# A change to a kernel

A Trainium2 kernel in raw Bass. Each change is traced through the code before it is run; then its result is given, and at the end why.

## The inputs

From the reference program:

~~~python
kernel_name = 'mk_cond_seq_d4_seqx_r4_3467d0'
~~~

The reference program's inputs, by name, type and shape:

~~~text
x: float32 [16, 256, 256]
cond_256: float32 [16, 64]
L0_cond_attn_gamma_w: float32 [256, 64]
L0_cond_attn_beta_w: float32 [256, 64]
L0_cond_W_q: float32 [256, 256]
L0_cond_W_k: float32 [256, 256]
L0_cond_W_v: float32 [256, 256]
L0_cond_W_o: float32 [256, 256]
L0_cond_attn_alpha_w: float32 [256, 64]
L0_cond_ffn_gamma_w: float32 [256, 64]
L0_cond_ffn_beta_w: float32 [256, 64]
L0_cond_gate_w: float32 [1024, 256]
L0_cond_hidden_w: float32 [1024, 256]
L0_cond_out_w: float32 [256, 1024]
L0_cond_out_b: float32 [256]
L0_cond_ffn_alpha_w: float32 [256, 64]
L1_cond_norm_w: float32 [256, 64]
L1_cond_up_w: float32 [2048, 256]
L1_cond_down_w: float32 [256, 1024]
L2_cond_Wd: float32 [128, 256]
L2_cond_bd: float32 [128]
L2_cond_Wu: float32 [256, 128]
L2_cond_bu: float32 [256]
L2_cond_Wdd: float32 [32768, 64]
L2_cond_bdd: float32 [32768]
L2_cond_Wdu: float32 [32768, 64]
L2_cond_bdu: float32 [32768]
L3_cond_weight: float32 [256]
L3_cond_bias: float32 [256]
L3_cond_lin_w: float32 [256, 64]
L3_cond_lin_b: float32 [256]
~~~

## The kernel

This version passes the check below. Parts that the changes do not touch are left out, as marked.

~~~python
from contextlib import ExitStack
import concourse.bass as bass
from concourse import mybir
F32 = mybir.dt.float32
F32R = mybir.dt.float32r
BF16 = mybir.dt.bfloat16
ALU = mybir.AluOpType
ACT = mybir.ActivationFunctionType
AX_X = mybir.AxisListType.X
P = 128
NB, T, D = 16, 256, 256
C = 64
DC = D // P
TT = T // P
H, DH = 16, 16
NPAIR = H // 2
F = 1024
# ... lines 18 to 29 left out
class Batch:
    def __init__(self, i, off=0):
        self.i, self.off = i, off
    def of(self, mul, add=0):
        return self.i * mul + (self.off * mul + add)
    def follows(self):
        return not isinstance(self.i, int) or self.i + self.off > 0
class Count:
    def __init__(self, sem, per=1):
        self.sem, self.per = sem, per
    def at(self, batch, k=None, back=0):
        return batch.of(self.per, (self.per if k is None else k) - back * self.per)
def known(eng, value):
    if not isinstance(value, int):
        eng.compute_val(value)
    return value
def build(nc, xT, condT, w_cond, w_qkvT, w_oT, w_ghT, w_outT, out_b, w_upT, w_downT,
          w_hyper, head_rows, adapt_w, adapt_b, bd, bu, ln_w, ln_b, lin_b, ident_in, out):
    with ExitStack() as ctx:
        def sb(name, shape, dt=F32, stack=ctx):
            return stack.enter_context(nc.sbuf_tensor(name, shape, dt))
        def sem(name, per=1):
            return Count(ctx.enter_context(nc.semaphore(name)), per)
        bank = [ctx.enter_context(nc.psum_tensor(f"bank{i}", [P, 512], F32)) for i in range(8)]
# ... lines 54 to 56 left out
        k_dram = nc.dram_tensor("k_dram", [H * DH, 2, T], F32, kind="Internal").ap()
# ... lines 58 to 67 left out
        cond_w = w_early[0:C, 0, :]
        w_down = w_early[:, 1, :]
# ... lines 70 to 73 left out
        up_lo = sb("up_lo", [P, DC, 2 * F], F32R)
        down = sb("down", [P, FC, D], BF16)
# ... lines 76 to 78 left out
        mean_w = sb("mean_w", [P, P])
        down_scale = sb("down_scale", [P, 1])
# ... lines 81 to 86 left out
        x_in = sb("x_in", [P, DC, T])
        x_res = sb("x_res", [P, DC, T])
        x1 = sb("x1", [P, DC, T])
        par_a1 = sb("par_a1", [P, 2, DC])
        par_a2 = sb("par_a2", [P, 3, DC])
        h1 = sb("h1", [P, DC, T])
        y1 = sb("y1", [P, T])
        k_stack = sb("k_stack", [P, H, T], F32R)
# ... lines 95 to 99 left out
        v_aug = sb("v_aug", [P, TT, H, 2 * DH])
# ... lines 101 to 115 left out
        with ExitStack() as st:
# ... lines 117 to 123 left out
            w_abs, w_mean, w_rec = (w_stats[:, i:i + 1] for i in range(3))
            ones = sb("ones", [P, P], stack=st)
# ... lines 126 to 139 left out
        raw = [(w_ghT[0:P, :], gh_hi[:, 0, :], gh_lo[:, 0, :]),
               (w_ghT[P:D, :], gh_hi[:, 1, :], gh_lo[:, 1, :]),
# ... lines 142 to 144 left out
               (w_upT[P:D, :], up_hi[:, 1, :], up_lo[:, 1, :])]
# ... lines 146 to 158 left out
        act_u = sb("act_u", [P, TT, F])
# ... lines 160 to 163 left out
        q_int = sb("q_int", [P, F], BF16)
        q_T = sb("q_T", [P, TT, FC, P], BF16)
        mlp_y = sb("mlp_y", [P, TT, D])
        x3 = sb("x3", [P, DC, T])
        adapt = sb("adapt", [P, 512])
        adapt_h = sb("adapt_h", [P, T])
        xc = sb("xc", [P, DC, T])
        sq4 = adapt[:].rearrange("p (c t) -> p c t", c=DC)
# ... lines 172 to 177 stand in the diff
        n2_act, n2_pe, n2_dve, n2_hi = sem("n2_act", DC + 2), sem("n2_pe"), sem("n2_dve", 7), sem("n2_hi")
        n3_act, n3_pe, n3_dve, n3_hi, n3_lo = sem("n3_act", 3), sem("n3_pe"), sem("n3_dve", 4), sem("n3_hi", DC), sem("n3_lo", DC)
        n4_act, n4_pe, n4_dve = sem("n4_act", 2), sem("n4_pe", 2), sem("n4_dve", 5)
        q_mm, k_mm, v_mm = sem("q_mm"), sem("k_mm"), sem("v_mm", TT)
# ... lines 182 to 194 left out
                                                     sem("x4_dve", 2))
        y4_ln, x5_pool = sem("y4_ln"), sem("x5_pool", 4)
        t_qT, t_down, t_y, t_yT, t_x3, t_ad, t_adh, t_au, t_mean, t_xc, t_sq, t_var, t_ln, t_guess, t_mul = (
            sem(n) for n in ("t_qT", "t_down", "t_y", "t_yT", "t_x3", "t_ad", "t_adh", "t_au", "t_mean", "t_xc", "t_sq", "t_var",
# ... lines 199 to 205 stand in the diff
        par_ready = sem("par_ready")
        tanh_act, table, ternary, abs_mm = sem("tanh_act"), sem("table"), sem("ternary"), sem("abs_mm")
        w_hi, w_lo = sem("w_hi"), sem("w_lo")
# ... lines 209 to 211 left out
        TABLE = 9 + 3 * DC
# ... lines 213 to 215 left out
        def rows(t):
            return t.rearrange("(c p) t -> p c t", p=P)
        def bat(b):
            return b.of(1)
        def batch_of(tensor, b):
            return tensor[bass.ds(bat(b), 1)].rearrange("o a b -> (o a) b")
        def cond_of(b, first, last):
            return cond_dram[:, bass.ds(bat(b), 1), first * DC:(last + 1) * DC].rearrange("p o k -> p (o k)")
# ... lines 224 to 229 stand in the diff
            run(Batch(2), Batch(1), Batch(0), Batch(3))
            with eng.Fori(3, NB - 1) as i:
                run(Batch(i), Batch(i, -1), Batch(i, -2), Batch(i, 1))
            run(Batch(NB - 1), Batch(NB - 2), Batch(NB - 3), None)
            drain(Batch(NB - 1), Batch(NB - 2))
        def maxima(c):
            return range(0, 3) if c == 0 else range(2 * c + 1, 2 * c + 3)
        def half(t):
            return slice(t * P, (t + 1) * P)
        def starts(b):
            return b is not None and not b.follows()
        with nc.Block() as block:
            @block.sync
            def _(sp):
                def load_x(b):
                    if b.follows():
                        sp.wait_ge(n1_dve.sem, n1_dve.at(b, back=1))
                    sp.dma_start(x_in[:], rows(batch_of(xT, b))).then_inc(x_in_dma.sem, 16)
                    sp.dma_start(par_a1[:].rearrange("p k c -> p (k c)"),
                                 cond_of(b, A_GAMMA, A_BETA)).then_inc(x_in_dma.sem, 16)
                def write_qk(b):
                    for x, dram in enumerate((q_dram, k_dram)):
# ... lines 252 to 259 stand in the diff
                                     qk_split[:, x].rearrange("p t l n -> p t (l n)").bitcast(F32)).then_inc(qk_dram_w.sem, 16)
                def stack_qk(b):
                    if b.follows():
                        sp.wait_ge(s_mm.sem, s_mm.at(b, back=1))
                    for a in range(2):
                        sp.dma_start(q_stack[64 * a + 63:64 * a + 64, :, :].bitcast(F32), zero_row).then_inc(stack_dma.sem, 16)
                    sp.wait_ge(qk_dram_w.sem, qk_dram_w.at(b))
                    for a in range(2):
                        even = slice(64 * a, 64 * a + 32, 2)
                        odd = slice(64 * a + 1, 64 * a + 32, 2)
                        third = slice(64 * a + 32, 64 * a + 64, 2)
# ... lines 271 to 284 stand in the diff
                        par_value = known(sp, n2_dve.at(b, back=1))
                        sp.wait_ge(x1_dve.sem, res_value)
                        sp.wait_ge(n2_dve.sem, par_value)
                    sp.dma_start(x_res[:], rows(batch_of(xT, b))).then_inc(x_res_dma.sem, 16)
                    sp.dma_start(par_a2[:].rearrange("p k c -> p (k c)"),
                                 cond_of(b, NEG_ALPHA, F_BETA)).then_inc(x_res_dma.sem, 16)
                def run(a, f, g, nxt):
# ... lines 292 to 300 left out
                    if g:
# ... lines 302 to 305 left out
                        else:
                            adapt_value = known(sp, au_mm.at(g, back=1))
                            par_value = known(sp, x5_pool.at(g, back=1))
# ... lines 309 to 314 left out
                        sp.dma_start(adapt[:, 256:512],
                                     delta_dram[:, bass.ds(g.of(1, NB), 1), :][0:P // 2]
                                     .rearrange("m o (q n) -> m (o q) n", n=D)).then_inc(adapt_dma.sem, 16)
                        sp.dma_start(par_g[:], cond_of(g, OFFSET, OFFSET))\
                            .then_inc(adapt_dma.sem, 16)
                    if a:
                        row_value = known(sp, max_row.at(a))
                        mm_value = known(sp, max_mm.at(a))
# ... lines 323 to 335 left out
                    if g:
                        sp.wait_ge(x5_pool.sem, x5_pool.at(g))
                        sp.dma_start(rows(batch_of(out, g)), xc[:]).then_inc(out_dma.sem, 16)
                def load_adapter(b):
# ... lines 340 to 345 left out
                    sp.dma_start(adapt[:, 256:512],
                                 delta_dram[:, bass.ds(b.of(1, NB), 1), :][0:P // 2]
                                 .rearrange("m o (q n) -> m (o q) n", n=D)).then_inc(adapt_dma.sem, 16)
                    sp.dma_start(par_g[:], cond_of(b, OFFSET, OFFSET))\
                        .then_inc(adapt_dma.sem, 16)
                def drain(f, g):
# ... lines 352 to 356 left out
                    sp.dma_start(rows(batch_of(out, g)), xc[:]).then_inc(out_dma.sem, 16)
                    load_adapter(f)
                    for t in range(TT):
                        sp.wait_ge(t_out.sem, DC * (t + 1))
                        sp.dma_start(rows(batch_of(out, f))[:, :, half(t)], xc[:, :, half(t)]).then_inc(out_dma.sem, 16)
                for c in range(DC):
                    sp.dma_start(x_in[:, c, :], rows(batch_of(xT, Batch(0)))[:, c, :]).then_inc(x_in_dma.sem, 16)
# ... lines 364 to 371 stand in the diff
                sp.wait_ge(init_dve.sem, 4)
                for a in range(2):
                    sp.dma_start(k_stack[64 * a + 63:64 * a + 64].rearrange("r (m a) n -> r a m n", a=2)[:, a].bitcast(F32),
                                 one_row).then_inc(init_dma.sem, 16)
                sp.dma_start(w_down.rearrange("p (c n) -> p c n", n=D), w_downT.rearrange("(c p) n -> p c n", p=P))\
                    .then_inc(down_in.sem, 16)
# ... lines 378 to 386 stand in the diff
                sp.wait_ge(table.sem, TABLE - 1)
                sp.dma_start(cond_dram,
                             par_t[:].rearrange("p b k c -> p b (k c)")).then_inc(cond_out.sem, 16)
                sp.wait_ge(cond_out.sem, 16)
                write_qk(Batch(1))
                whole(sp, run, drain)
                sp.wait_ge(out_dma.sem, 16 * (NB + 1))
            @block.gpsimd
            def _(pool):
                def layer_out(b):
# ... lines 397 to 402 left out
                    for c in range(DC):
                        pool.tensor_scalar(xc[:, c, :], xc[:, c, :], neg_w2[:, c:c + 1], par_g[:, c:c + 1], ALU.mult, ALU.add)\
                            .then_inc(x5_pool.sem, 1)
                def sum_a(b):
                    pool.wait_ge(n1_act.sem, n1_act.at(b, 1))
                    pool.tensor_tensor(h1[:, 0, :], h1[:, 0, :], h1[:, 1, :], ALU.add).then_inc(n1_sum.sem, 1)
                def sum_g(b):
                    pool.wait_ge(n3_act.sem, n3_act.at(b, 1))
                    pool.tensor_tensor(sq3[:, 0, :], sq3[:, 0, :], sq3[:, 1, :], ALU.add).then_inc(n3_sum.sem, 1)
                def sum_x(b):
                    pool.wait_ge(x4_dve.sem, x4_dve.at(b))
                    pool.tensor_tensor(adapt_h[:], x3[:, 0, :], x3[:, 1, :], ALU.add).then_inc(n4_sum.sem, 1)
                def sum_square_x(b):
                    pool.wait_ge(n4_act.sem, n4_act.at(b, 1))
                    pool.tensor_tensor(sq4[:, 0, :], sq4[:, 0, :], sq4[:, 1, :], ALU.add).then_inc(n4_sum.sem, 1)
                def low_part(n, quarters=range(4)):
                    _, hi, lo = raw[n]
                    pool.wait_ge(w_hi.sem, n + 1)
                    for q in quarters:
                        part = slice(512 * q, 512 * (q + 1))
                        pool.tensor_tensor(lo[:, part], w_raw[:, n, part], hi[:, part].bitcast(F32), ALU.subtract)\
                            .then_inc(w_lo.sem, 1)
                def run(a, f, g, nxt):
# ... lines 426 to 444 left out
                    if g:
                        if starts(g):
                            pool.wait_ge(table.sem, TABLE)
# ... lines 448 to 450 left out
                        pool.tensor_tensor(adapt[:], adapt[:], adapt_base[:], ALU.add).then_inc(adapt_w_ready.sem, 1)
# ... lines 452 to 457 left out
                def adapter_weights(b):
                    pool.wait_ge(adapt_dma.sem, adapt_dma.at(b))
                    pool.tensor_tensor(adapt[:], adapt[:], adapt_base[:], ALU.add).then_inc(adapt_w_ready.sem, 1)
# ... lines 461 to 470 left out
                def hyper_load(n):
                    if n >= 4:
                        pool.wait_ge(hyper_mm.sem, n - 3 if n < EARLY else n - 1)
# ... lines 474 to 480 stand in the diff
                low_part(1)
                pool.wait_ge(max_dma.sem, max_dma.at(Batch(0)))
# ... lines 483 to 489 stand in the diff
            @block.tensor
            def _(pe):
                def mean(at, src):
                    for c in range(DC):
                        mm = pe.matmul(at, mean_w[:], src[:, c, :], start=(c == 0), stop=(c == DC - 1))
                    return mm
                def mean_of_sum(at, total):
                    return pe.matmul(at, mean_w[:], total, start=True, stop=True)
                def norm_a(b, summed=False):
                    pe.wait_ge(n1_act.sem, n1_act.at(b, 1))
                    if summed:
                        pe.wait_ge(n1_sum.sem, n1_sum.at(b, back=2))
                        mean_of_sum(bank[4][:, 0:T], h1[:, 0, :]).then_inc(n1_pe.sem, 1)
                    else:
                        mean(bank[4][:, 0:T], h1).then_inc(n1_pe.sem, 1)
                def project_qk(b, only=(0, 1), second=False):
                    pe.wait_ge(n1_dve.sem, n1_dve.at(b))
# ... lines 507 to 510 left out
                    for x, done in ((0, q_mm), (1, k_mm)):
                        if x not in only:
                            continue
                        for t in range(2):
                            for c in range(DC):
                                mm = pe.matmul(halves(x)[:, t, :], w_qkv[:, c, x * D + t * P:x * D + (t + 1) * P], h1[:, c, :],
                                               start=(c == 0), stop=(c == DC - 1))
                        mm.then_inc(done.sem, 1)
                def project_v(b, t):
                    pe.wait_ge(n1_dve.sem, n1_dve.at(b))
                    if t == 0 and b.follows():
                        pe.wait_ge(o_dve.sem, o_dve.at(b, 5, back=1))
                    for c in range(DC):
                        mm = pe.matmul(halves(2)[:, t, :], h1[:, c, t * P:(t + 1) * P], w_qkv[:, c, 2 * D:3 * D],
                                       start=(c == 0), stop=(c == DC - 1))
                    mm.then_inc(v_mm.sem, 1)
# ... lines 527 to 533 stand in the diff
                    if n == 1:
                        pe.wait_ge(qk_lo.sem, qk_lo.at(split, 2))
                    if n == 2:
                        pe.wait_ge(v_ready.sem, v_ready.at(b))
                    if n >= 3:
                        pe.wait_ge(max_red.sem, max_red.at(b, n - 2))
                    pe.matmul(bank[n % 3][:], q_stack[:, pair, qt * P:(qt + 1) * P],
                              k_stack[:, 2 * pair:2 * pair + 2, :], start=True, stop=True).then_inc(max_mm.sem, 1)
# ... lines 542 to 546 left out
                def scores(b, h, nxt=None):
# ... lines 548 to 552 left out
                    if h == 6 and nxt:
                        pe.wait_ge(n1_dve.sem, n1_dve.at(nxt, 4))
                    for k in range(TT):
                        mm = pe.matmul(halves(SCORE_BANKS[h])[:, k, :], k_stack[:, h, k * P:(k + 1) * P], q_stack[:, h // 2, :],
# ... lines 557 to 574 left out
                def norm_f(b):
                    if b.follows():
                        pe.wait_ge(g_dve.sem, g_dve.at(b, back=1))
                    for c in range(DC):
                        pe.wait_ge(n2_act.sem, n2_act.at(b, c + 1))
                        mm = pe.matmul(bank[4][:, 0:T], mean_w[:], h2[:, c, :], start=(c == 0), stop=(c == DC - 1))
                    mm.then_inc(n2_pe.sem, 1)
                def gate(b, c):
# ... lines 583 to 588 left out
                    for x in range(2):
                        n = 0
                        for w, h in ((gh_hi, h2_hi), (gh_lo, h2_hi), (gh_hi, h2_lo)):
                            for d in range(DC):
                                mm = pe.matmul(at[:, x, :], w[:, d, x * F + c * P:x * F + (c + 1) * P], h[:, d, :],
# ... lines 594 to 608 left out
                def drain_norm_g(b):
                    pe.wait_ge(n3_act.sem, n3_act.at(b, 1))
                    for t in range(TT):
                        for c in range(DC):
                            mm = pe.matmul(bank[3][:, t:t + 1], sq3[:, c, t * P:(t + 1) * P], mean_w[:, 0:1],
# ... lines 614 to 621 left out
                def norm_g(b, g=None):
# ... lines 623 to 627 left out
                    for t in range(TT):
                        mm = pe.matmul(bank[7][:, t:t + 1], sq3[:, 0, t * P:(t + 1) * P], mean_w[:, 0:1], start=True, stop=True)
# ... lines 630 to 702 left out
                def run(a, f, g, nxt):
                    if starts(f):
                        pe.wait_ge(abs_mm.sem, 1)
                        pe.wait_ge(ternary.sem, TERNARY)
# ... lines 707 to 709 left out
                        pe.wait_ge(small_in.sem, 16 * 6)
                    for c in range(FC + 2):
# ... lines 712 to 720 left out
                        if a and c == FC - 1:
                            if starts(a):
                                pe.wait_ge(small_in.sem, 16 * 6)
                            max_turn(a)
                        if nxt and f and c == FC:
                            pe.wait_ge(g_dve.sem, g_dve.at(f, 7))
                            norm_a(nxt, summed=True)
# ... lines 728 to 731 left out
                        if a and c == FC - 2:
                            max_scores(a, 15)
                        if starts(a) and c in (6, 8, 9):
# ... lines 735 to 742 stand in the diff
                    if a:
                        for h in range(3, 5):
                            scores(a, h)
# ... lines 746 to 771 left out
                    if a:
                        if starts(a):
                            pe.wait_ge(wo_in.sem, 16)
# ... lines 775 to 795 left out
                def tail_down(t):
                    pe.wait_ge(t_qT.sem, t + 1)
                    for c in range(FC):
                        mm = pe.matmul(bank[DOWN[t]][:, 0:D], q_T[:, t, c, :], down[:, c, :], start=(c == 0), stop=(c == FC - 1))
# ... lines 800 to 824 left out
                def drain(f, g):
# ... lines 826 to 856 left out
                    tail_adapter_down(f, 1)
                    tail_mean(0)
                    tail_adapter_up(1)
# ... lines 860 to 866 stand in the diff
                        for c in range(DC):
                            mm = pe.matmul(to[:, (m * DC + c) * NB:(m * DC + c + 1) * NB],
                                           cond_w[:, m * D + c * P:m * D + (c + 1) * P], cond_t[0:C, 0:NB],
                                           start=True, stop=True)
# ... lines 871 to 886 stand in the diff
                def square(dst, src, count):
                    act.activation(dst, src, ACT.Square).then_inc(count.sem, 1)
                def guess(y, bank_n, eps, count, b, k):
# ... lines 890 to 900 stand in the diff
                        act.wait_ge(n1_dve.sem, n1_dve.at(b, back=1))
                    guess(y1, 4, eps_rms, n1_act, b, 2)
                def split_qk(b, second=False):
                    if second:
                        act.wait_ge(qk_dram_w.sem, qk_dram_w.at(b, back=1))
# ... lines 906 to 910 left out
                def copy_v(b):
                    act.wait_ge(v_mm.sem, v_mm.at(b))
                    to = v_aug[:].rearrange("p k h w -> p (k h) w").rearrange("p (c a j) w -> p c a j w", a=2, j=4)
                    at = bank[2][:].rearrange("p (c a j r) -> p c a j r", a=2, j=4, r=DH)
                    for a in range(2):
                        act.activation(to[:, :, a, :, DH * a:DH * (a + 1)], at[:, :, a], ACT.Copy).then_inc(v_ready.sem, 1)
# ... lines 917 to 921 left out
                def exps(b, h):
                    act.wait_ge(s_mm.sem, s_mm.at(b, h + 1))
                    if h == 0:
                        act.wait_ge(qk_dram_w.sem, qk_dram_w.at(b if b.follows() else Batch(1)))
                    if h >= SLOTS:
                        act.wait_ge(pv_mm.sem, pv_mm.at(b, (h - SLOTS) // 4 + 1))
                    act.activation(probs[:, h % SLOTS], halves(SCORE_BANKS[h]), ACT.Exp, scale=float(H / D) ** 0.5).then_inc(s_exp.sem, 1)
# ... lines 929 to 933 left out
                def square_f(b):
# ... lines 935 to 937 left out
                    for c in range(DC):
                        act.wait_ge(x1_dve.sem, x1_dve.at(b, c + 1))
                        square(h2[:, c, :], x1[:, c, :], n2_act)
# ... lines 941 to 948 left out
                def bias_x1(b):
                    act.wait_ge(n2_dve.sem, n2_dve.at(b, 4))
                    act.wait_ge(par_f_dma.sem, par_f_dma.at(b))
                    for c in range(DC):
                        act.activation(x1[:, c, :], x1[:, c, :], ACT.Identity, bias=par_f[:, 1, c:c + 1]).then_inc(x1_bias.sem, 1)
# ... lines 954 to 963 left out
                def square_g(b):
# ... lines 965 to 967 left out
                    square(sq3[:], x2_new[:], n3_act)
# ... lines 969 to 995 left out
                def square_x(b):
                    act.wait_ge(n4_dve.sem, n4_dve.at(b, 2))
                    square(sq4, xc[:], n4_act)
# ... lines 999 to 1012 left out
                def raw_load(n):
                    src, dst = raw[n][0], w_raw[:, n, :]
                    if len(src.shape) == 3:
                        dst = dst.rearrange("p (c n) -> p c n", n=D)
                    act.dma_start(dst, src).then_inc(raw_in[n].sem, 16)
                def high_part(n):
                    act.wait_ge(raw_in[n].sem, 16)
                    if n >= 3:
                        act.wait_ge(cond_mm.sem, 2)
                        act.wait_ge(ternary.sem, TERNARY)
                    act.activation(raw[n][1], w_raw[:, n, :], ACT.Copy).then_inc(w_hi.sem, 1)
                def run(a, f, g, nxt):
# ... lines 1025 to 1028 left out
                    for c in range(FC + 1):
# ... lines 1030 to 1035 left out
                        if nxt and f and c == 1:
                            square_a(nxt)
# ... lines 1038 to 1044 left out
                    if nxt and f:
                        guess_a(nxt)
# ... lines 1047 to 1076 left out
                    if f:
                        guess_g(f)
                    if g:
                        guess_x(g)
# ... lines 1081 to 1087 stand in the diff
                        for s in range(4):
                            act.wait_ge(hyper_out[s].sem, 16 * NHY // 4)
                    if f:
                        act.preload_act_table_set("gelu_and_others")
# ... lines 1092 to 1145 left out
                act.wait_ge(x_in_dma.sem, 32)
                square(h1[:], x_in[:], n1_act)
                act.wait_ge(consts.sem, 4)
                guess_a(Batch(0))
                act.wait_ge(qkv_in.sem, 16)
                raw_load(0)
                raw_load(1)
# ... lines 1153 to 1166 stand in the diff
                whole(act, run, drain)
            @block.vector
            def _(dve):
                def newton(b, y, n, eps, count, k, to=None):
                    v = bank[n][:, 0:T]
                    dve.scalar_tensor_tensor(v, v, eps, y[:], ALU.add, ALU.mult).then_inc(count.sem, 1)
                    dve.wait_ge(count.sem, count.at(b, k + 1))
                    dve.tensor_tensor(v, v, y[:], ALU.mult).then_inc(count.sem, 1)
                    dve.wait_ge(count.sem, count.at(b, k + 2))
                    to = y[:] if to is None else to
                    dve.scalar_tensor_tensor(to, v, 3.0, y[:], ALU.subtract, ALU.mult).then_inc(count.sem, 1)
# ... lines 1178 to 1187 stand in the diff
                        dve.tensor_scalar(h1[:, c, :], h1[:, c, :], par_a1[:, 0, c:c + 1], par_a1[:, 1, c:c + 1],
                                          ALU.mult, ALU.add).then_inc(n1_dve.sem, 1)
                def low_qk(b, only=(0, 1)):
                    for x in only:
# ... lines 1192 to 1194 left out
                def row_max(b, n):
# ... lines 1196 to 1200 left out
                    dve.tensor_reduce(neg_max[:, qt, :, pair:pair + 1].rearrange("p a o -> p (a o)"), halves(n % 3), AX_X, ALU.max,
                                      negate=True).then_inc(max_red.sem, 1)
                def normalise(b, u, between=None):
                    k = 8 * u
                    even, odd = rows_of[:, 0:1], rows_of[:, 1:2]
# ... lines 1206 to 1212 left out
                    dve.tensor_scalar(den_raw[:], tile[:, 0, :], odd, None, ALU.mult).then_inc(o_dve.sem, 1)
                    dve.wait_ge(o_dve.sem, o_dve.at(b, k + 1))
                    dve.scalar_tensor_tensor(den_raw[:], tile[:, 1, :], even, den_raw[:], ALU.mult, ALU.add).then_inc(o_dve.sem, 1)
                    dve.wait_ge(o_dve.sem, o_dve.at(b, k + 2))
                    dve.tensor_copy(idle, eps_rms)
                    dve.stream_shuffle(den[:], den_raw[:], [(DH + i) % 32 for i in range(32)]).then_inc(o_dve.sem, 1)
                    dve.tensor_scalar(num, tile[:, 0, :], even, None, ALU.mult).then_inc(o_dve.sem, 1)
                    dve.wait_ge(o_dve.sem, o_dve.at(b, k + 4))
                    dve.scalar_tensor_tensor(num, tile[:, 1, :], odd, num, ALU.mult, ALU.add).then_inc(o_dve.sem, 1)
# ... lines 1222 to 1232 left out
                def residual_1(b, chunks=range(DC)):
# ... lines 1234 to 1236 left out
                    for c in chunks:
                        dve.wait_ge(wo_mm.sem, wo_mm.at(b, c + 1))
                        dve.scalar_tensor_tensor(x1[:, c, :], bank[WO_BANKS[c]][:, 0:T], par_a2[:, 0, c:c + 1], x_res[:, c, :],
                                                 ALU.mult, ALU.add).then_inc(x1_dve.sem, 1)
                def norm_f(b):
                    dve.wait_ge(n2_act.sem, n2_act.at(b))
                    newton(b, y2, 4, EPS_RMS, n2_dve, 0, to=bank[4][:, 0:T])
                def scaled_f(b):
                    dve.tensor_tensor(h2[:], x1[:], wide(bank[4][:, 0:T]), ALU.mult).then_inc(n2_dve.sem, 1)
                    dve.wait_ge(n2_dve.sem, n2_dve.at(b, 4))
                    for c in range(DC):
                        dve.tensor_scalar(h2[:, c, :], h2[:, c, :], par_a2[:, 1, c:c + 1], par_a2[:, 2, c:c + 1],
                                          ALU.mult, ALU.add).then_inc(n2_dve.sem, 1)
# ... lines 1250 to 1260 left out
                def residual_2(b):
# ... lines 1262 to 1267 left out
                    for c in range(DC):
                        dve.scalar_tensor_tensor(x2_new[:, c, :], halves(3)[:, c, :], par_f[:, 0, c:c + 1], x1[:, c, :],
                                                 ALU.mult, ALU.add).then_inc(x2_dve.sem, 1)
                def norm_g(b, at=7):
                    v = bank[at][:, 0:TT]
                    dve.wait_ge(n3_act.sem, n3_act.at(b))
                    dve.scalar_tensor_tensor(v, v, EPS_RMS, y3[:], ALU.add, ALU.mult).then_inc(n3_dve.sem, 1)
# ... lines 1275 to 1294 left out
                def quantise_max(b, t):
                    dve.wait_ge(u_dve.sem, u_dve.at(b, UC * t + UC))
                    m = slice(t, t + 1)
                    dve.tensor_reduce(q_max[:, m], act_u[:, t], AX_X, ALU.max, apply_absolute_value=True).then_inc(q_dve.sem, 1)
                def quantise_factors(b, t):
                    m, k = slice(t, t + 1), 7 * t
# ... lines 1301 to 1305 left out
                    dve.reciprocal(q_scale[:, m], q_clip[:, m]).then_inc(q_dve.sem, 1)
                    dve.tensor_scalar(q_back[:, m], q_clip[:, m], down_scale[:], 1.0 / 127.0, ALU.mult, ALU.mult)\
# ... lines 1308 to 1310 left out
                def quantise_round(b, t):
                    m, k = slice(t, t + 1), 7 * t
                    dve.wait_ge(q_dve.sem, q_dve.at(b, k + 5))
                    dve.tensor_scalar(act_u[:, t], act_u[:, t], q_scale[:, m], MAGIC, ALU.mult, ALU.add).then_inc(q_dve.sem, 1)
# ... lines 1315 to 1335 left out
                def residual_3(b):
# ... lines 1337 to 1340 left out
                    dve.tensor_tensor(x3[:], halves(6), x2[:], ALU.add).then_inc(x3_dve.sem, 1)
                def relu(b):
# ... lines 1343 to 1345 left out
                    dve.tensor_scalar(adapt_h[:], bank[7][:, 0:T], bd_c[:], 0.0, ALU.add, ALU.max).then_inc(ad_h.sem, 1)
                def residual_4(b):
                    dve.wait_ge(au_mm.sem, au_mm.at(b))
                    for c in range(DC):
                        dve.scalar_tensor_tensor(x3[:, c, :], halves(6)[:, c, :], bu_c[:, c:c + 1], x3[:, c, :], ALU.add, ALU.add)\
# ... lines 1351 to 1360 left out
                    newton(b, y4, 6, EPS_LN, n4_dve, 2)
                def hyper_evict(n):
                    dve.wait_ge(hyper_mm.sem, n + 1)
# ... lines 1364 to 1369 stand in the diff
                    for n in range(4):
                        part = slice(512 * n, 512 * (n + 1))
                        dve.wait_ge(ternary.sem, 4 + 3 * n)
                        dve.tensor_scalar(w_part[:], w_down[:, part], w_rec, MAGIC, ALU.mult, ALU.add).then_inc(ternary.sem, 1)
                        dve.wait_ge(ternary.sem, 5 + 3 * n)
                        dve.tensor_scalar(w_part[:], w_part[:], MAGIC, 1.0, ALU.subtract, ALU.min).then_inc(ternary.sem, 1)
                        dve.wait_ge(ternary.sem, 6 + 3 * n)
                        dve.tensor_scalar(down_all[:, part], w_part[:], -1.0, None, ALU.max).then_inc(ternary.sem, 1)
                def run(a, f, g, nxt):
                    if starts(f):
                        dve.wait_ge(consts.sem, 6)
                        dve.wait_ge(ternary.sem, TERNARY)
# ... lines 1382 to 1397 left out
                    if nxt and f:
                        norm_a(nxt)
                    if g:
                        scaled_y(g)
                    if nxt and f:
                        scaled_a(nxt)
# ... lines 1404 to 1442 left out
                def tail_qT(t):
                    dve.wait_ge(qT_mm.sem, qT_mm.at(Batch(NB - 1), t + 1))
                    dve.tensor_scalar(q_T[:, t].rearrange("p c n -> p (c n)"), bank[TURN[t]][:].bitcast(BF16), -128.0, None, ALU.max)\
                        .then_inc(t_qT.sem, 1)
                def tail_y(t):
                    dve.wait_ge(t_down.sem, t + 1)
                    dve.tensor_scalar(mlp_y[:, t, :], bank[DOWN[t]][:, 0:D], q_back[:, t:t + 1], None, ALU.mult).then_inc(t_y.sem, 1)
                def tail_x3(t):
                    dve.wait_ge(t_yT.sem, t + 1)
                    dve.tensor_tensor(x3[:, :, half(t)], bank[TURN[t]][:, 0:D].rearrange("p (c n) -> p c n", n=P),
                                      x2_new[:, :, half(t)], ALU.add).then_inc(t_x3.sem, 1)
                def tail_relu(t):
                    dve.wait_ge(t_ad.sem, t + 1)
                    dve.tensor_scalar(adapt_h[:, half(t)], bank[DOWN[t]][:, 0:P], bd_c[:], 0.0, ALU.add, ALU.max)\
                        .then_inc(t_adh.sem, 1)
                def tail_x4(t):
                    dve.wait_ge(t_au.sem, t + 1)
                    for c in range(DC):
                        dve.scalar_tensor_tensor(x3[:, c, half(t)], bank[TURN[t]][:, c * P:(c + 1) * P], bu_c[:, c:c + 1],
                                                 x3[:, c, half(t)], ALU.add, ALU.add).then_inc(t_x4.sem, 1)
# ... lines 1463 to 1469 left out
                def tail_norm(t):
                    v, y = bank[TURN[t]][:, 0:P], y4[:, half(t)]
                    dve.wait_ge(t_guess.sem, t + 1)
                    dve.scalar_tensor_tensor(v, v, EPS_LN, y, ALU.add, ALU.mult).then_inc(t_newton.sem, 1)
# ... lines 1474 to 1528 left out
                dve.memset(mean_w[:], 1.0 / D).then_inc(consts.sem, 1)
                dve.memset(ones[:], 1.0).then_inc(consts.sem, 1)
                dve.memset(eps_rms, EPS_RMS).then_inc(consts.sem, 1)
                dve.memset(eps_ln, EPS_LN).then_inc(consts.sem, 1)
                dve.memset(q_stack[:].bitcast(F32), 0.0).then_inc(init_dve.sem, 1)
                dve.memset(zero_row, 0.0).then_inc(init_dve.sem, 1)
                dve.memset(one_row, 1.0).then_inc(init_dve.sem, 1)
                dve.memset(v_aug[:], 1.0).then_inc(init_dve.sem, 1)
# ... lines 1537 to 1553 stand in the diff
                dve.tensor_scalar(par[:, NEG_ALPHA], src[:, 2], -1.0, None, ALU.mult).then_inc(table.sem, 1)
                dve.tensor_scalar(par[:, F_GAMMA], src[:, 3], -0.5, None, ALU.mult).then_inc(table.sem, 1)
                dve.tensor_copy(par[:, F_BETA], src[:, 4]).then_inc(table.sem, 1)
                dve.tensor_scalar(par[:, L1_SCALE], src[:, 6], 1.0, None, ALU.add).then_inc(table.sem, 1)
                dve.tensor_copy(par[:, F_ALPHA], src[:, 5]).then_inc(table.sem, 1)
                for c in range(DC):
                    dve.tensor_scalar(tanh_t[:, c, :], tanh_t[:, c, :], ln_b_c[:, c:c + 1], ln_w_c[:, c:c + 1],
                                      ALU.add, ALU.mult).then_inc(table.sem, 1)
                dve.wait_ge(table.sem, 7 + DC)
                for c in range(DC):
                    dve.tensor_scalar(par[:, ALPHA_B, c, :], par[:, F_ALPHA, c, :], out_b_c[:, c:c + 1], None,
                                      ALU.mult).then_inc(table.sem, 1)
                    dve.tensor_scalar(par[:, OFFSET, c, :], tanh_t[:, c, :], ln_b_c[:, c:c + 1], None, ALU.add)\
                        .then_inc(table.sem, 1)
                dve.wait_ge(table.sem, 7 + 3 * DC)
                dve.tensor_copy(par_t[:].rearrange("p b k c -> p k c b"), par[:]).then_inc(table.sem, 1)
                dve.wait_ge(small_in.sem, 16 * 6)
                dve.wait_ge(table.sem, TABLE - 1)
                dve.scalar_tensor_tensor(adapt_base[:], adapt_bias[:], 0.1, adapt_base[:], ALU.mult, ALU.add)\
# ... lines 1573 to 1589 stand in the diff
def kernel(**inputs):
    import numpy as np
    import concourse.bacc as bacc
    from concourse.bass_utils import run_bass_kernel_spmd
    v = {k: np.asarray(a) for k, a in inputs.items()}
    t = lambda name: v[name].T
    wdd = v["L2_cond_Wdd"].reshape(BN, D, C).transpose(2, 1, 0).reshape(C, D * BN)
    wdu = v["L2_cond_Wdu"].reshape(D, BN, C).transpose(2, 1, 0).reshape(C, D * BN)
    def chunked(a):
        return a.reshape(DC, P, BN).transpose(1, 0, 2).reshape(P, DC * BN)
    arrays = {
        "xT": v["x"].transpose(0, 2, 1),
        "condT": t("cond_256"),
        "w_cond": np.concatenate([t(n) for n in (
# ... lines 1604 to 1606 left out
        "w_oT": t("L0_cond_W_o").reshape(DC, 2, 4, DH, D).transpose(0, 2, 1, 3, 4).reshape(D, D),
        "head_rows": np.stack([(np.arange(P) // DH + 1) % 2, np.arange(P) // DH % 2], axis=1).astype(np.float32),
# ... lines 1609 to 1615 left out
        "adapt_b": np.concatenate([chunked(v["L2_cond_bdd"].reshape(BN, D).T), v["L2_cond_bdu"].reshape(D, BN).T], axis=1),
# ... lines 1617 to 1630 left out
~~~

## The check

Each version is built for the chip and then run in the instruction-level simulator with its race detector on. The run must end, and the outputs must be finite and agree with the reference within bounds. A version can fail by a data race, a semaphore race, a deadlock, NaN or inf, wrong values, a read of memory that it has not written, or a refusal by the build. The simulator fills memory that was never written with NaN and refuses most reads of bytes that still belong to an earlier tile.

## Change 1, to the kernel above

~~~diff
--- before.py
+++ after.py
@@ -172,6 +172,7 @@
         y4 = sb("y4", [P, T])
         x_in_dma, x_res_dma = sem("x_in_dma", 32), sem("x_res_dma", 32)
         qk_dram_w, stack_dma = sem("qk_dram_w", 32), sem("stack_dma", 16 * 14)
+        first_k_dma = sem("first_k_dma")
         max_dma = sem("max_dma", 32)
         par_f_dma, adapt_dma, out_dma = sem("par_f_dma", 16), sem("adapt_dma", 64), sem("out_dma", 16)
         n1_act, n1_pe, n1_dve = sem("n1_act", 3), sem("n1_pe"), sem("n1_dve", 6)
@@ -199,7 +200,7 @@
                              "t_ln", "t_guess", "t_mul"))
         t_x4, t_newton, t_out = sem("t_x4", DC), sem("t_newton", 3), sem("t_out", DC)
         TURN, DOWN = (0, 2), (1, 4)
-        cond_in, vec_in, small_in, qkv_in, wo_in = sem("cond_in"), sem("vec_in"), sem("small_in"), sem("qkv_in"), sem("wo_in")
+        cond_in, cond_late, vec_in, small_in, qkv_in, wo_in = sem("cond_in"), sem("cond_late"), sem("vec_in"), sem("small_in"), sem("qkv_in"), sem("wo_in")
         raw_in = [sem(f"raw_in{i}") for i in range(NRAW)]
         down_in, cond_mm, cond_out, init_dma = sem("down_in"), sem("cond_mm"), sem("cond_out"), sem("init_dma")
         blank, consts, init_dve, init_pool = sem("blank"), sem("consts"), sem("init_dve"), sem("init_pool")
@@ -224,6 +225,15 @@
         def hyper_store(eng, n):
             eng.dma_start(delta_dram[4 * n:4 * n + 4].rearrange("g r n -> (g r) n"), hyper_s[n % 4])\
                 .then_inc(hyper_out[n % 4].sem, 16)
+        def stack_k(eng, count):
+            for a in range(2):
+                even = slice(64 * a, 64 * a + 32, 2)
+                odd = slice(64 * a + 1, 64 * a + 32, 2)
+                third = slice(64 * a + 32, 64 * a + 64, 2)
+                for rows_at, part in ((even, 0), (odd, 0), (third, 1)):
+                    src = k_dram[:, part].rearrange("(m a r) n -> a r m n", a=2, r=DH)[a]
+                    to = k_stack[rows_at].rearrange("r (m a) n -> r a m n", a=2)[:, a]
+                    eng.dma_start(to.bitcast(F32), src).then_inc(count.sem, 16)
         def whole(eng, run, drain):
             run(Batch(0), None, None, Batch(1))
             run(Batch(1), Batch(0), None, Batch(2))
@@ -252,8 +262,10 @@
                         hi_value = known(sp, qk_hi.at(b, x + 1))
                         lo_value = known(sp, qk_lo.at(b, x + 1))
                         if b.follows():
-                            left_value = known(sp, stack_dma.at(b, back=1))
+                            left_value = known(sp, stack_dma.at(b, 16 * 8, back=1))
                             sp.wait_ge(stack_dma.sem, left_value)
+                        if starts(Batch(b.i, b.off - 1)) if isinstance(b.i, int) else False:
+                            sp.wait_ge(first_k_dma.sem, 16 * 6)
                         sp.wait_ge(qk_hi.sem, hi_value)
                         sp.wait_ge(qk_lo.sem, lo_value)
                         sp.dma_start(dram.rearrange("(t p) l n -> p t (l n)", p=P),
@@ -271,14 +283,8 @@
                         for rows_at, part in ((even, 0), (odd, 1), (third, 0)):
                             src = q_dram[:, part].rearrange("(m a r) n -> a r m n", a=2, r=DH)[a]
                             sp.dma_start(q_stack[rows_at].bitcast(F32), src).then_inc(stack_dma.sem, 16)
-                    for a in range(2):
-                        even = slice(64 * a, 64 * a + 32, 2)
-                        odd = slice(64 * a + 1, 64 * a + 32, 2)
-                        third = slice(64 * a + 32, 64 * a + 64, 2)
-                        for rows_at, part in ((even, 0), (odd, 0), (third, 1)):
-                            src = k_dram[:, part].rearrange("(m a r) n -> a r m n", a=2, r=DH)[a]
-                            to = k_stack[rows_at].rearrange("r (m a) n -> r a m n", a=2)[:, a]
-                            sp.dma_start(to.bitcast(F32), src).then_inc(stack_dma.sem, 16)
+                    if b.follows():
+                        stack_k(sp, stack_dma)
                 def load_res(b):
                     if b.follows():
                         res_value = known(sp, x1_dve.at(b, back=1))
@@ -364,8 +370,11 @@
                 sp.wait_ge(blank.sem, 1)
                 sp.dma_start(cond_t[0:C, 0:NB], condT).then_inc(cond_in.sem, 16)
                 sp.dma_start(cond_t[C:P, NB:2 * NB], condT).then_inc(cond_in.sem, 16)
-                sp.dma_start(cond_w, w_cond).then_inc(cond_in.sem, 16)
+                sp.dma_start(cond_w[:, 0:2 * D], w_cond[:, 0:2 * D]).then_inc(cond_in.sem, 16)
                 sp.dma_start(w_qkv[:], w_qkvT.rearrange("(c p) n -> p c n", p=P)).then_inc(qkv_in.sem, 16)
+                for c in range(DC):
+                    sp.dma_start(x1[:, c, :], rows(batch_of(xT, Batch(1)))[:, c, :]).then_inc(x_in_dma.sem, 16)
+                sp.dma_start(cond_w[:, 2 * D:], w_cond[:, 2 * D:]).then_inc(cond_late.sem, 16)
                 for dst, src in ((ln_w_c[:], ln_w), (lin_b_c, lin_b), (ln_b_c, ln_b), (out_b_c, out_b)):
                     sp.dma_start(dst, src).then_inc(vec_in.sem, 16)
                 sp.wait_ge(init_pool.sem, 2)
@@ -378,9 +387,6 @@
                 for dst, src in ((ident, ident_in), (rows_of, head_rows), (bd_c, bd), (bu_c, bu), (adapt_base, adapt_w), (adapt_bias, adapt_b)):
                     sp.dma_start(dst[:], src).then_inc(small_in.sem, 16)
                 sp.dma_start(w_o[:], w_oT.rearrange("(c p) n -> p c n", p=P)).then_inc(wo_in.sem, 16)
-                sp.wait_ge(n1_dve.sem, n1_dve.at(Batch(0)))
-                for c in range(DC):
-                    sp.dma_start(x_in[:, c, :], rows(batch_of(xT, Batch(1)))[:, c, :]).then_inc(x_in_dma.sem, 16)
                 sp.wait_ge(init_dma.sem, 32)
                 write_qk(Batch(0))
                 stack_qk(Batch(0))
@@ -474,7 +480,11 @@
                     pool.dma_start(hyper[slot(n)][:], w_hyper[:, n * HYW:(n + 1) * HYW]).then_inc(hyper_in[slot(n)].sem, 16)
                 pool.memset(pool_idle, 0.0).then_inc(init_pool.sem, 1)
                 pool.memset(k_stack[:].bitcast(F32), 0.0).then_inc(init_pool.sem, 1)
-                pool.wait_ge(stack_dma.sem, stack_dma.at(Batch(0)))
+                pool.wait_ge(init_dma.sem, 32)
+                pool.wait_ge(qk_dram_w.sem, qk_dram_w.at(Batch(0)))
+                stack_k(pool, first_k_dma)
+                pool.wait_ge(stack_dma.sem, stack_dma.at(Batch(0), 16 * 8))
+                pool.wait_ge(first_k_dma.sem, 16 * 6)
                 for n in range(3):
                     hyper_load(n)
                 low_part(0)
@@ -483,7 +493,7 @@
                 for n in range(3, EARLY):
                     hyper_load(n)
                 low_part(2)
-                pool.wait_ge(stack_dma.sem, stack_dma.at(Batch(1)))
+                pool.wait_ge(stack_dma.sem, stack_dma.at(Batch(1), 16 * 8))
                 for n in range(EARLY, EARLY + 2):
                     hyper_load(n)
                 whole(pool, run, drain)
@@ -527,7 +537,9 @@
                 def max_scores(b, n):
                     pair, qt = n // 2, n % 2
                     if n == 0:
-                        pe.wait_ge(stack_dma.sem, stack_dma.at(b))
+                        pe.wait_ge(stack_dma.sem, stack_dma.at(b, 16 * 8))
+                        if starts(b):
+                            pe.wait_ge(first_k_dma.sem, 16 * 6)
                     split = b if b.follows() else Batch(1)
                     if n == 0:
                         pe.wait_ge(qk_lo.sem, qk_lo.at(split, 1))
@@ -735,8 +747,14 @@
                             hyper_product((6, 8, 9).index(c))
                         if starts(f) and c != FC:
                             hyper_product(EARLY + min(c, FC))
+                    if starts(a):
+                        pe.wait_ge(table.sem, TABLE - 1)
+                        pe.wait_ge(ternary.sem, 1)
+                        pe.matmul(bank[5][:, 0:1], ones[:], w_abs, start=True, stop=True).then_inc(abs_mm.sem, 1)
                     if a:
                         for h in range(0, 3):
+                            if starts(a) and h == 2:
+                                pe.wait_ge(ternary.sem, 2)
                             scores(a, h)
                     if g:
                         mlp_down(g, 1)
@@ -860,7 +878,11 @@
                     tail_var(0)
                     tail_mean(1)
                     tail_var(1)
+                def keep_busy(n):
+                    for _ in range(n):
+                        pe.matmul(bank[2][:, 0:P], mean_w[:], mean_w[:], start=True, stop=True)
                 pe.wait_ge(consts.sem, 4)
+                keep_busy(6)
                 norm_a(Batch(0))
                 def cond_products(kinds, to):
                     for m in kinds:
@@ -871,16 +893,15 @@
                     mm.then_inc(cond_mm.sem, 1)
                 pe.wait_ge(cond_in.sem, 48)
                 cond_products((0, 1), bank[3])
+                keep_busy(8)
                 pe.wait_ge(qkv_in.sem, 16)
                 project_qk(Batch(0))
                 project_v(Batch(0), 0)
                 project_v(Batch(0), 1)
+                norm_a(Batch(1))
+                pe.wait_ge(cond_late.sem, 16)
                 cond_products(range(2, 8), bank[5])
-                norm_a(Batch(1))
                 project_qk(Batch(1), second=True)
-                pe.wait_ge(table.sem, TABLE - 1)
-                pe.wait_ge(ternary.sem, 1)
-                pe.matmul(bank[5][:, 0:1], ones[:], w_abs, start=True, stop=True).then_inc(abs_mm.sem, 1)
                 whole(pe, run, drain)
             @block.scalar
             def _(act):
@@ -890,11 +911,11 @@
                     act.activation(y[:], bank[bank_n][:, 0:T], ACT.Ln, bias=eps).then_inc(count.sem, 1)
                     act.wait_ge(count.sem, count.at(b, k))
                     act.activation(y[:], y[:], ACT.Exp, scale=-0.5).then_inc(count.sem, 1)
-                def square_a(b):
+                def square_a(b, x=x_in):
                     act.wait_ge(x_in_dma.sem, x_in_dma.at(b))
                     if b.follows():
                         act.wait_ge(v_mm.sem, v_mm.at(b, back=1))
-                    square(h1[:], x_in[:], n1_act)
+                    square(h1[:], x[:], n1_act)
                 def guess_a(b):
                     act.wait_ge(n1_pe.sem, n1_pe.at(b))
                     if b.follows():
@@ -1081,7 +1102,7 @@
                     if a:
                         guess_f(a)
                     if starts(a):
-                        act.wait_ge(stack_dma.sem, stack_dma.at(nxt))
+                        act.wait_ge(stack_dma.sem, stack_dma.at(nxt, 16 * 8))
                         raw_load(3)
                         raw_load(4)
                     if starts(f):
@@ -1153,14 +1174,14 @@
                 split_qk(Batch(0))
                 act.wait_ge(init_dve.sem, 4)
                 copy_v(Batch(0))
-                square_a(Batch(1))
+                square_a(Batch(1), x1)
+                guess_a(Batch(1))
                 act.wait_ge(cond_mm.sem, 2)
                 act.wait_ge(vec_in.sem, 64)
                 for c in range(DC):
                     act.activation(tanh_t[:, c, :], bank[5][:, (14 + c) * NB:(15 + c) * NB], ACT.Tanh,
                                    bias=lin_b_c[:, c:c + 1]).then_inc(tanh_act.sem, 1)
                 act.preload_act_table_set("natural_log_exp_and_others")
-                guess_a(Batch(1))
                 high_part(0)
                 split_qk(Batch(1), second=True)
                 high_part(1)
@@ -1178,10 +1199,10 @@
                     dve.wait_ge(count.sem, count.at(b, k + 3))
                 def wide(y):
                     return y.rearrange("p (o t) -> p o t", o=1).broadcast_to([P, DC, T])
-                def norm_a(b):
+                def norm_a(b, x=x_in):
                     dve.wait_ge(n1_act.sem, n1_act.at(b))
                     newton(b, y1, 4, EPS_RMS, n1_dve, 0, to=bank[4][:, 0:T])
-                    dve.tensor_tensor(h1[:], x_in[:], wide(bank[4][:, 0:T]), ALU.mult).then_inc(n1_dve.sem, 1)
+                    dve.tensor_tensor(h1[:], x[:], wide(bank[4][:, 0:T]), ALU.mult).then_inc(n1_dve.sem, 1)
                 def scaled_a(b):
                     dve.wait_ge(n1_dve.sem, n1_dve.at(b, 4))
                     for c in range(DC):
@@ -1364,6 +1385,14 @@
                     dve.wait_ge(hyper_out[n % 4].sem, 16 * (n // 4))
                     dve.tensor_scalar(hyper_s[n % 4], bank[6 + n % 2][:], 0.1, None, ALU.mult).then_inc(hyper_ev_dve.sem, 1)
                 def ternary_down():
+                    dve.wait_ge(down_in.sem, 16)
+                    dve.tensor_reduce(w_abs, w_down, AX_X, ALU.add, apply_absolute_value=True).then_inc(ternary.sem, 1)
+                    dve.wait_ge(abs_mm.sem, 1)
+                    dve.tensor_scalar(w_mean, bank[5][:, 0:1], 1.0 / (F * D), 1e-5, ALU.mult, ALU.max).then_inc(ternary.sem, 1)
+                    dve.wait_ge(ternary.sem, 2)
+                    dve.reciprocal(w_rec, w_mean).then_inc(ternary.sem, 1)
+                    dve.wait_ge(ternary.sem, 3)
+                    dve.reciprocal(down_scale[:], w_rec).then_inc(ternary.sem, 1)
                     w_part = adapt_bias
                     dve.wait_ge(table.sem, TABLE)
                     down_all = down[:].rearrange("p c n -> p (c n)")
@@ -1537,17 +1566,20 @@
                 dve.wait_ge(consts.sem, 4)
                 first = bank[3][:, 0:4 * NB].rearrange("p (m c b) -> p m c b", m=2, c=DC)
                 src = bank[5][:, 0:16 * NB].rearrange("p (m c b) -> p m c b", m=8, c=DC)
+                norm_a(Batch(0))
                 dve.wait_ge(cond_mm.sem, 1)
                 dve.tensor_scalar(par[:, A_GAMMA], first[:, 0], -0.5, None, ALU.mult).then_inc(table.sem, 1)
                 dve.tensor_copy(par[:, A_BETA], first[:, 1]).then_inc(table.sem, 1)
                 dve.wait_ge(table.sem, 2)
                 dve.tensor_copy(par_a1[:], par[:, A_GAMMA:A_BETA + 1, :, 0]).then_inc(par_ready.sem, 1)
                 dve.wait_ge(par_ready.sem, 1)
-                norm_a(Batch(0))
                 scaled_a(Batch(0))
                 low_qk(Batch(0))
                 dve.wait_ge(n1_dve.sem, n1_dve.at(Batch(0)))
                 dve.tensor_copy(par_a1[:], par[:, A_GAMMA:A_BETA + 1, :, 1]).then_inc(par_ready.sem, 1)
+                norm_a(Batch(1), x1)
+                dve.wait_ge(par_ready.sem, 2)
+                scaled_a(Batch(1))
                 dve.wait_ge(vec_in.sem, 64)
                 dve.wait_ge(cond_mm.sem, 2)
                 dve.wait_ge(tanh_act.sem, DC)
@@ -1573,17 +1605,6 @@
                     .then_inc(table.sem, 1)
                 dve.tensor_copy(ident_bf[:], ident[:]).then_inc(consts.sem, 1)
                 dve.scalar_tensor_tensor(neg_w2[:], ln_w_c[:], -0.5, ln_w_c[:], ALU.mult, ALU.mult).then_inc(consts.sem, 1)
-                dve.wait_ge(par_ready.sem, 2)
-                norm_a(Batch(1))
-                scaled_a(Batch(1))
-                dve.wait_ge(down_in.sem, 16)
-                dve.tensor_reduce(w_abs, w_down, AX_X, ALU.add, apply_absolute_value=True).then_inc(ternary.sem, 1)
-                dve.wait_ge(abs_mm.sem, 1)
-                dve.tensor_scalar(w_mean, bank[5][:, 0:1], 1.0 / (F * D), 1e-5, ALU.mult, ALU.max).then_inc(ternary.sem, 1)
-                dve.wait_ge(ternary.sem, 2)
-                dve.reciprocal(w_rec, w_mean).then_inc(ternary.sem, 1)
-                dve.wait_ge(ternary.sem, 3)
-                dve.reciprocal(down_scale[:], w_rec).then_inc(ternary.sem, 1)
                 low_qk(Batch(1))
                 whole(dve, run, drain)
 _OUT = (NB, D, T)
~~~

### Trace

1. The diff, in order.
 - New semaphore `first_k_dma`; new semaphore `cond_late`; new helper `stack_k`, six DMAs from `k_dram` to `k_stack`.
 - `write_qk`: the `stack_dma` wait takes `16 * 8`, plus a `first_k_dma` wait for batch 1.
 - `stack_qk`: k copies only when `b.follows()`.
 - SP prologue: `w_cond` split in two DMAs; batch 1's x goes to `x1` early, counted on `x_in_dma`; the old wait on `n1_dve` and the load into `x_in` are gone.
 - Pool prologue: first `stack_k`, waits rewritten.
 - PE: `max_scores` waits; the abs matmul into `bank[5]` moves into `run`; `keep_busy` writes `bank[2]`; `norm_a(Batch(1))` goes before the second condition products.
 - ACT: `square_a` takes a source, `guess_a(Batch(1))` is earlier, the raw load wait is renumbered.
 - DVE: `norm_a` takes a source, both batches' norms are earlier, and the w_abs statistics go into `ternary_down`.

2. Counting `stack_dma`, `per` = 224. Batch 0 now issues 2 zero rows and 6 q copies: 8 × 16 = 128. Batch 1 issues 14 copies, reaching 352; batch 2 reaches 576. `at(b, 128)` gives 128, 352, 576, and for batch 15 it gives 3488 = 128 + 15 × 224. With `back=1`, batch 1 waits for 128. Each value is the full total at that moment, so none is a partial count. The numbering agrees.

3. Is `k_dram` safe for batch 1? `if starts(Batch(b.i, b.off - 1)) if isinstance(b.i, int) else False`: for `Batch(1)` the inner batch is 1 − 1 = 0, so `follows()` is false and the wait for 96 is emitted. For `Batch(2)` it is not needed. For `Batch(0)` the inner index is −1, and `starts` would also be true: `follows()` tests `-1 > 0`, false. So does `write_qk(Batch(0))` wait for `first_k_dma` at 96?

4. That wait sits after the `if b.follows():` block, at its outer indentation, so it is not guarded by `follows()`. `Batch(0)` has `i = 0`, an int, `off = 0`. The test builds `Batch(0, -1)`. `starts` returns `b is not None and not b.follows()`. `follows` is `not isinstance(self.i, int) or self.i + self.off > 0`, giving `False or -1 > 0`, false. Therefore `starts` is True and SP executes `sp.wait_ge(first_k_dma.sem, 16 * 6)` inside `write_qk(Batch(0))`, before either DMA to `q_dram` or `k_dram`.

5. Who increments `first_k_dma`? Only `stack_k(pool, first_k_dma)`. Pool runs `pool.wait_ge(qk_dram_w.sem, qk_dram_w.at(Batch(0)))` in front of it, value 32. `qk_dram_w` is incremented only by the printed DMAs in `write_qk`, on SP, behind the wait of step 4. SP waits for 96 from Pool and Pool waits for 32 from SP. The helper's condition is a Python one, resolved at build, and nothing printed increments either semaphore elsewhere. This is a cycle on every schedule.

6. Could precedence rescue it? `if A if C else False:` evaluates C, `isinstance(0, int)`, True, then A, True. For batch 0 the body is emitted. The lines left out cannot alter `Batch` or `starts`, both printed whole.

7. `x_in_dma`. Before, batch 1's loads waited for `n1_dve` of batch 0. Now SP issues the two `x_in` DMAs, waits for `blank` 1, then issues the condition loads, `w_qkv` and two `x1` DMAs, all without a wait for 32. ACT runs `act.wait_ge(x_in_dma.sem, 32)` before `square(h1[:], x_in[:], n1_act)`. Four DMAs can be in flight, 64 increments in all. The Trainium skill's DMA page states that two DMAs in flight sharing one semaphore can let a wait pass before the earlier one has landed, and that completion is not FIFO per issuing engine. So increments of the `x1` loads could meet the wait meant for `x_in`. The line that increments `blank` is left out, but SP's printed stream holds no wait for `x_in_dma` there. This is a semaphore race.

8. Which is met first? The ambiguous wait of step 7 belongs to the very first ACT instructions, and the increments concerned are issued before SP reaches `write_qk(Batch(0))`. The two faults differ in kind: the cycle of step 5 holds on every schedule and stops the run, while step 7 is reported when the detector sees two unordered increments able to meet a wait. It is reached while the program is still progressing.

9. `x1` as a source. `square_a(Batch(1), x1)` waits for 64, the full count; `norm_a(Batch(1), x1)` waits for `n1_act` of batch 1, after ACT's read. `residual_1(0)` writes `x1` later on DVE, after that same wait, which covers ACT's read, and after the wait for `n1_dve` 10 in `scaled_a(Batch(1))`, which covers DVE's own read. This closes.

10. `h1` and `bank[4]` for batch 1: ACT's square waits for `v_mm` of batch 0; PE's mean waits for `n1_act` 4; ACT's guess waits for `n1_pe` 2 and `n1_dve` 6; DVE waits for `n1_act` 6. `par_a1` is rewritten after `n1_dve` 6 and read after `par_ready` 2. Ordered.

11. `keep_busy` writes columns 0 to 127 of `bank[2]` with fp32 `mean_w` after `consts` 4; `project_v` writes there later on the same engine with `start` on its first matmul, and matmuls complete in program order as the TensorE page has it. `cond_late` 16 guards the second part of `cond_w`, from column `2 * D` on. The place where DVE calls `ternary_down` is left out, so the moved abs matmul stays undecided.

12. Weighing. The step 5 cycle is certain: SP cannot start the first q/k write, Pool cannot start `stack_k`, and PE's `max_scores` never gets its count. The step 7 race is earlier in program time but depends on how unordered DMA increments are judged. Certainty ranks the hang first, with the semaphore race a close alternative. The forecast is that the run will not finish.

Verdict before the run: it deadlocks (chance of passing: 2 in 100).

### Result

The version failed with a semaphore race.

~~~text
SemaphoreRace: SP (I-59) increments semaphore 100:x_in_dma from 32 to 48 and is not ordered after Activation (I-3140)'s wait for it >= 32, which can be met by SP (I-52) (incremented it to 16), SP (I-53) (incremented it to 32) and also by SP (I-53) (incremented it to 32) and this update: on hardware the wait may pass after either.
~~~

## Trying a fix

Step 7 found this race: I-52 and I-53 are the `x_in` loads reaching 16 and 32, SP I-59 the first `x1` load, Activation I-3140 the wait. Order `x1` after 32 so later totals hold. Steps 4-5's separate cycle needs the `first_k_dma` wait restricted to following batches.

~~~diff
--- before.py
+++ after.py
@@ -265,5 +265,5 @@
                             left_value = known(sp, stack_dma.at(b, 16 * 8, back=1))
                             sp.wait_ge(stack_dma.sem, left_value)
-                        if starts(Batch(b.i, b.off - 1)) if isinstance(b.i, int) else False:
+                        if isinstance(b.i, int) and b.follows() and starts(Batch(b.i, b.off - 1)):
                             sp.wait_ge(first_k_dma.sem, 16 * 6)
                         sp.wait_ge(qk_hi.sem, hi_value)
@@ -373,4 +373,5 @@
                 sp.dma_start(cond_w[:, 0:2 * D], w_cond[:, 0:2 * D]).then_inc(cond_in.sem, 16)
                 sp.dma_start(w_qkv[:], w_qkvT.rearrange("(c p) n -> p c n", p=P)).then_inc(qkv_in.sem, 16)
+                sp.wait_ge(x_in_dma.sem, 32)
                 for c in range(DC):
                     sp.dma_start(x1[:, c, :], rows(batch_of(xT, Batch(1)))[:, c, :]).then_inc(x_in_dma.sem, 16)
~~~

SP issues the `x1` loads only after both counted `x_in` increments, so neither can stand in for them; 64 remains batch 1's total. `write_qk(Batch(0))` no longer waits for Pool, while `Batch(1)` still waits for 96 before overwriting `k_dram`. No space or count changes. The main risk is the moved abs matmul: the call of `ternary_down` is left out, and a call ahead of row maxima that PE needs could form another cycle. Chance of passing: 77 in 100.

The patched version passed the check.

The run confirms that both hunks together suffice for the check; the patched version was not run on a chip. It cures the race: the `x1` increments now come after those that the wait for 32 counts. The added wait gives up the overlap of the `x1` loads, and of SP's later DMAs, with the `x_in` loads; a semaphore of their own would keep it, if batch 1's wait moved to it and the later totals of `x_in_dma` were lowered by 32. No run tested the `first_k_dma` hunk alone.

## Why change 1 failed

For a wait for at least a count, an increment that it did not count is safe when it is ordered after the wait, or after the increments that the wait counted. The message applies this rule, and the DMA page cited in step 7 gives the reason. Before the change `sp.wait_ge(n1_dve.sem, n1_dve.at(Batch(0)))` protected the wait for 32: it held batch 1's load until batch 0's norm, and so the Scalar engine's wait, was over. By that page a chip could read a stale part of `x_in`; not run.

The trace in hindsight. Step 7 found the reported race, with its lines and the right rule. Step 8 saw that it is reached first, yet step 12 set it aside: "Certainty ranks the hang first". It assumed the race was only possible. Whether an increment is ordered after a wait, or after the increments that it counts, depends on the program, not on timing, and no printed line gave either order. The prologue shows those DMAs issued before SP reaches `write_qk(Batch(0))`.

The cycle of steps 4 to 6 is sound on the printed code. No run shows it, and the patched version does not have it.

Step 9 holds: 64 is the sum of all four loads, and `load_x` for batch 2 first waits for batch 1's `n1_dve`, which comes after that square. The reported fault lies in the lower wait for 32. Step 3 left its question open and step 4 answered it.

To carry over. When a DMA is issued earlier and the wait in front of it is deleted, list every wait on its semaphore and check that its increments are ordered after each lower wait, or after the increments which that wait counts. If such a race comes earlier in the program than a certain hang, forecast the race.
